# A change to a kernel

A Trainium2 kernel in raw Bass. Each change is traced through the code before it is run; then its result is given, and at the end why.

## The reference

~~~python
import numpy as np
import jax
import jax.numpy as jnp
def _softmax(x, axis=-1):
    return jax.nn.softmax(x, axis=axis)
def _gelu(x):
    return jax.nn.gelu(x, approximate=True)
def _silu(x):
    return jax.nn.silu(x)
def _sigmoid(x):
    return jax.nn.sigmoid(x)
def _layernorm(x, axis=-1, eps=1e-05):
    m = jnp.mean(x, axis=axis, keepdims=True)
    v = jnp.var(x, axis=axis, keepdims=True)
    return (x - m) / jnp.sqrt(v + eps)
def _scatter_add(tgt, idx, src, axis=0):
    return tgt.at[idx].add(src)
def _segment_sum(src, seg, n):
    return jax.ops.segment_sum(src, seg, n)
kernel_name = 'mk_adj_preln_d1_adj_r2_d2340b'
def setup_inputs(seed: int=0):
    np.random.seed(seed)
    _w = jnp.asarray
    def _rec_inputs():
        import jax
        import jax.numpy as jnp
        _gk = jax.random.key(seed)
        x = -0.0005207 + 1.001 * jax.random.normal(jax.random.fold_in(_gk, 1), (8192, 128), jnp.float32)
        _a = jax.random.bernoulli(jax.random.fold_in(_gk, 2), 0.000244141, (8192, 8192))
        _a = jnp.logical_or(_a, jnp.swapaxes(_a, -1, -2))
        _a = jnp.logical_or(_a, jnp.eye(8192, dtype=bool))
        _af = _a.astype(jnp.float32)
        _af = _af * jax.random.uniform(jax.random.fold_in(_gk, 3), (8192, 8192), jnp.float32, 0.05, 1)
        adj = _af
        return (x, adj)
    x, adj = _rec_inputs()
    def _L0_gnn_setup():
        import jax, jax.numpy as jnp
        import numpy as np
        N = 4096
        D_IN = 128
        D_OUT = 128
        key = jax.random.key(seed)
        k1, k2, k3 = jax.random.split(key, 3)
        x = jax.random.normal(k1, (N, D_IN), dtype=jnp.float32)
        adj = jax.random.uniform(k2, (N, N), dtype=jnp.float32)
        W = jax.random.normal(k3, (D_OUT, D_IN), dtype=jnp.float32) * (1.0 / np.sqrt(D_IN))
        return {'x': x, 'adj': adj, 'W': W}
    _L0_gnn_all = _L0_gnn_setup()
    _L0_gnn_in = {k: v for k, v in _L0_gnn_all.items() if k in ('W',)}
    del _L0_gnn_all
    return {'x': x, 'adj': adj, 'L0_gnn_W': _L0_gnn_in['W']}
def reference(x, adj, L0_gnn_W):
    import jax
    import jax.numpy as jnp
    def _L0_gnn_ref(x, adj, W):
        import jax, jax.numpy as jnp
        import numpy as np
        N = 4096
        D_IN = 128
        D_OUT = 128
        A_hat = adj + jnp.eye(adj.shape[0], dtype=adj.dtype)
        d_inv_sqrt = jnp.sum(A_hat, axis=1) ** (-0.5)
        A_norm = d_inv_sqrt[:, None] * A_hat * d_inv_sqrt[None, :]
        support = x @ W.T
        out = A_norm @ support
        return jax.nn.relu(out)
    h = jnp.maximum(_layernorm(x, axis=-1), 0.0)
    x = x + _L0_gnn_ref(h, adj, L0_gnn_W)
    return x
_drawn_inputs = setup_inputs
def setup_inputs(seed=0):
    import zlib
    import numpy as np
    out = dict(_drawn_inputs(seed))
    spreads = {}
    factors = {}
    for name, (base, spread) in spreads.items():
        noise = np.random.default_rng([zlib.crc32(name.encode()), seed]).standard_normal(out[name].shape)
        drawn = base * np.exp(spread * noise) if base else spread * noise
        out[name] = jnp.asarray(drawn.astype(out[name].dtype))
    for name, factor in factors.items():
        out[name] = (out[name] * factor).astype(out[name].dtype)
    return out
~~~

## The kernel

This version passes the check below.

~~~python
import concourse.bass as bass
from concourse import mybir
from contextlib import ExitStack
F32 = mybir.dt.float32
F32R = mybir.dt.float32r
ALU = mybir.AluOpType
ACT = mybir.ActivationFunctionType
AX = mybir.AxisListType
def gnn_kernel(nc: bass.Bass, x: bass.AP, adj: bass.AP, w: bass.AP, out: bass.AP):
    P = 128
    N, D = x.shape
    B = 4
    Q = P // B
    G = 512
    NB = N // G
    NT = N // P
    R = G // P
    C = G // Q
    CELL = N // B // NB
    BAND = 1
    KEPT = 3
    MOST = 3
    SLOTS = 4
    AHEAD = 3
    HALVES = 2
    TURNS = 3
    BANKS = 5
    DVE_C = 4
    FIRST = 4
    JUNKS = 3
    XC = 4
    TX = NT // XC
    EPS = 1e-5
    CHAIN_X = 6
    FAR_ROWS = NB - 1 - BAND
    THIRD_OF_ACC = {10: (0, 3, 6, 9), 6: (1, 4)}
    THIRD_OWN = (2, 5, 8, 11)
    AGAIN_ROWS = [2, 13, 5, 11, 8, 12, 0, 1, 3, 4, 6, 7, 9, 10]
    EARLY_TO = 13
    ROW_BANKS = 3
    END_BANKS = [3, 4, 1, 2, 0]
    adj_v = adj.rearrange("(bb u r) (b j) -> u b r bb j", bb=B, u=NB, b=B)
    adj_far = adj.rearrange("(bb u r) (b j) -> u r bb b j", bb=B, u=NB, b=B)
    x_v = x.rearrange("(b t r) f -> b r t f", b=B, t=NT, r=Q)
    out_v = out.rearrange("(b t r) f -> b r t f", b=B, t=NT, r=Q)
    def split(first, end):
        n = end - first
        k = -(-n // MOST)
        return [(first + n * i // k, n * (i + 1) // k - n * i // k) for i in range(k)] if n > 0 else []
    landing = []
    far, left, near, again, early = {}, {}, {}, {}, {}
    thirds = sorted(u for rows in THIRD_OF_ACC.values() for u in rows) + list(THIRD_OWN)
    next_cell = [u + BAND + 1 + (u in thirds) for u in range(FAR_ROWS)]
    began_at = list(next_cell)
    for u in range(NB):
        cells = NB - KEPT - u
        far[u] = []
        widths = [] if cells <= 0 else [cells] if cells <= MOST * B else [MOST * B, cells - MOST * B]
        for k, width in enumerate(widths):
            per = min(B, MOST * B // width)
            for bb in range(0, B, per):
                far[u].append(len(landing))
                landing.append(("far", u, bb, min(per, B - bb), NB - cells + k * MOST * B, width))
        left[u] = []
        for v, n in split(0, u):
            left[u].append(len(landing))
            landing.append(("left", u, v, n, 0, 0))
        near[u] = len(landing)
        landing.append(("near", u, u, min(KEPT, NB - u), 0, 0))
        early[u] = []
        if u <= EARLY_TO:
            for i in range(FAR_ROWS - 1, -1, -1):
                if next_cell[i] + MOST <= u:
                    early[u].append(len(landing))
                    landing.append(("again", i, next_cell[i], MOST, 0, 0))
                    next_cell[i] += MOST
    AGAIN = len(landing)
    for u in AGAIN_ROWS:
        again[u] = []
        for v, n in split(next_cell[u], NB):
            again[u].append(len(landing))
            landing.append(("again", u, v, n, 0, 0))
    slot_of = [m % SLOTS for m in range(len(landing))]
    before_in_slot, landed = [], []
    for m in range(len(landing)):
        earlier = [k for k in range(m) if slot_of[k] == slot_of[m]]
        before_in_slot.append(earlier[-1] if earlier else None)
        landed.append(16 * sum(2 * landing[k][3] if landing[k][0] == "far" else B for k in earlier + [m]))
    by_act = [sum(landing[k][0] != "again" for k in range(m + 1)) for m in range(len(landing))]
    by_dve = [sum(landing[k][0] in ("left", "near") for k in range(m + 1)) for m in range(len(landing))]
    order, began, column_at, stripe_at = [], {}, {}, {}
    def column(s):
        column_at[s] = len(order)
        for i in ([s - 2] if s - 2 in thirds else []) + list(range(max(0, s - BAND), s + 1)):
            order.append((i, s, None))
    for s in range(NB):
        stripe_at[s] = len(order)
        own = [(landing[m][1], v, m) for m in left[s] + early[s] for v in range(landing[m][2], landing[m][2] + landing[m][3])]
        before = 0 if NB - 1 - s - BAND > 4 or len(early[s - 1]) > 1 else min(FIRST, max(0, s - 1))
        order += own[:before]
        if s > 0:
            column(s - 1)
        order += own[before:]
    stripe_at[NB] = len(order)
    rest = [(u, v, m) for u in AGAIN_ROWS for m in again[u] for v in range(landing[m][2], landing[m][2] + landing[m][3])]
    order += rest[:FIRST]
    column(NB - 1)
    order += rest[FIRST:]
    place = {(u, v): n for n, (u, v, m) in enumerate(order)}
    middle = [(u, v) for u, v, m in order if u + BAND < v < began_at[u] or (m is not None and landing[m][0] == "again"
                                                                            and v < next_cell[u] and v == landing[m][2])]
    def group(u, v):
        if v <= u + BAND:
            return "row", u
        if v >= next_cell[u]:
            return "end", AGAIN_ROWS.index(u)
        return "middle", middle.index((u, v if v < began_at[u] else v - (v - began_at[u]) % MOST))
    def bank_of(g):
        kind, k = g
        return k % ROW_BANKS if kind == "row" else ROW_BANKS + k % 2 if kind == "middle" else END_BANKS[k % BANKS]
    merges_of = [max([k + 1 for k in range(len(middle)) if middle[k][0] == u], default=0) for u in range(NB)]
    first_of, last_of = {}, {}
    for n, (u, v, m) in enumerate(order):
        g = group(u, v)
        first_of.setdefault(g, n)
        last_of[g] = n
    sums_at = [stripe_at[u + 1] - MOST * len(early[u]) for u in range(NB)]
    fold_at, totals_at, scale_at = ([min(sums_at[u] + k, column_at[u]) for u in range(NB)] for k in (2, 3, 5))
    folded_by = [sum(2 if far[k] else 1 for k in range(u + 1)) for u in range(NB)]
    masked_by = [sum(2 if far[k] or k == NB - KEPT else 1 for k in range(u + 1)) for u in range(NB)]
    finals = [u for u in range(FAR_ROWS, NB)] + AGAIN_ROWS
    def last_final(n):
        return last_of[("row", finals[n]) if n < NB - FAR_ROWS else ("end", n - (NB - FAR_ROWS))]
    def combined_at(n):
        return last_final(n) + 5
    ctx = ExitStack()
    with ctx:
        def sb(name, shape, dt=F32):
            return ctx.enter_context(nc.sbuf_tensor(name, shape, dt))
        def pb(name, shape):
            return ctx.enter_context(nc.psum_tensor(name, shape, F32))
        def sem(name):
            return ctx.enter_context(nc.semaphore(name))
        ident = sb("ident", [P, P])
        fold = sb("fold", [P, B, Q])
        spread = sb("spread", [P, B, Q // R, R])
        few = sb("few", [P, Q])
        block_of = sb("block_of", [P, R])
        far_of = sb("far_of", [P, R])
        own_mask = sb("own_mask", [P, R, B])
        support = sb("support", [P, NT, D])
        acc = sb("acc", [D, FAR_ROWS, G])
        slot = [sb(f"slot{i}", [P, MOST * C * CELL]) for i in range(SLOTS)]
        kept_cell = sb("kept_cell", [P, 4, C, CELL])
        adjT = [sb(f"adjT{i}", [P, R // HALVES, G]) for i in range(TURNS)]
        junk = [sb(f"junk{i}", [P, MOST * CELL], mybir.dt.bfloat16) for i in range(JUNKS)]
        PIECES = max(len(left[u]) for u in range(NB)) + 1
        part = [sb(f"part{i}", [P, PIECES, C]) for i in range(2)]
        folded = sb("folded", [P, C])
        own_quarter = sb("own_quarter", [P, B])
        far_sum = [sb(f"far_sum{i}", [P, 2 * B]) for i in range(2)]
        by_block = sb("by_block", [P, R, C])
        far_by_block = sb("far_by_block", [P, R, B])
        sums_of = sb("sums_of", [P, R, C + B + 1])
        total = sb("total", [P, R])
        power = sb("power", [P, TX])
        dinv = sb("dinv", [P, NT])
        stats = acc[:, 4, :NT * 6].rearrange("p (t s) -> p t s", s=6)
        mean, gap, var, rstd, shift = (acc[:, 5, i * NT:(i + 1) * NT] for i in range(5))
        w_sb, wT, ones_at = (acc[:, 6, i * P:(i + 1) * P] for i in range(3))
        h = [acc[:, i, :].rearrange("p (r d) -> p r d", d=D) for i in range(2)]
        hT = [acc[:, 2 + i, :] for i in range(2)]
        last_a = kept_cell[:, 2:].rearrange("p k c j -> p (k c j)")
        fin = [last_a[:, i * G:(i + 1) * G] for i in range(2)]
        y = [last_a[:, (2 + i) * G:(3 + i) * G].rearrange("p (r d) -> p r d", d=D) for i in range(2)]
        xin = [last_a[:, (4 + i) * G:(5 + i) * G].rearrange("p (r d) -> p r d", d=D) for i in range(2)]
        o = [last_a[:, (6 + i) * G:(7 + i) * G].rearrange("p (r d) -> p r d", d=D) for i in range(2)]
        bank = [pb(f"bank{i}", [P, G]) for i in range(BANKS)]
        pre = [pb(f"pre{i}", [P, G]) for i in range(2)]
        sums_bank = pb("sums_bank", [P, R * (C + B)])
        hT_bank, sup_bank = (bank[0], bank[1]), (bank[2], bank[3])
        ld_w, ident_ok, few_ok, masks_ok, wT_ps, wT_ok = sem("ld_w"), sem("ident_ok"), sem("few_ok"), sem("masks_ok"), sem("wT_ps"), sem("wT_ok")
        ld_x = [sem(f"ld_x{i}") for i in range(XC)]
        ld_slot = [sem(f"ld_slot{i}") for i in range(SLOTS)]
        copied = sem("copied")
        stats_chain, stats_ok, var_ok, rstd_ok = sem("stats_chain"), sem("stats_ok"), sem("var_ok"), sem("rstd_ok")
        h_ok, hT_ps, hT_ok, sup_ps, sup_ok = sem("h_ok"), sem("hT_ps"), sem("hT_ok"), sem("sup_ps"), sem("sup_ok")
        act_freed, dve_freed = sem("act_freed"), sem("dve_freed")
        junk_done = sem("junk_done")
        both_far = sem("both_far")
        added_ok, few_copied = sem("added_ok"), sem("few_copied")
        folded_ok, sums_ps, masked_ok, total_ok, root_ok = (
            sem("folded_ok"), sem("sums_ps"), sem("masked_ok"), sem("total_ok"), sem("root_ok"))
        s_ready = sem("s_ready")
        t_done, used, kept_acc = sem("t_done"), sem("used"), sem("kept_acc")
        merged = sem("merged")
        act_piece = sem("act_piece")
        fin_ok, back_done, y_sum, y_ok, o_ok = sem("fin_ok"), sem("back_done"), sem("y_sum"), sem("y_ok"), sem("o_ok")
        ld_xin = [sem(f"ld_xin{i}") for i in range(2)]
        st_out = [sem(f"st_out{i}") for i in range(2)]
        block = ctx.enter_context(nc.Block())
        def piece(m):
            n = landing[m][3]
            return slot[slot_of[m]][:, :C * n * CELL].rearrange("p (c j) -> p c j", c=C)
        def far_block(m):
            kind, u, bb, n, v, cells = landing[m]
            return slot[slot_of[m]][:, :n * B * cells * CELL].rearrange("p (a k) -> p a k", a=n)
        def kept(u, v):
            if v == u:
                return kept_cell[:, 0]
            if v == u + 1:
                return kept_cell[:, 1 + u % 2]
            for first, rows in THIRD_OF_ACC.items():
                if u in rows:
                    return acc[:, first:first + C * CELL // G, :].rearrange("p a g -> p (a g)").rearrange(
                        "p (c j) -> p c j", c=C)
            return kept_cell[:, 3]
        def load_cells(queue, quarters, m):
            kind, u, v, n = landing[m][:4]
            for b in quarters:
                queue.dma_start(piece(m)[b * Q:(b + 1) * Q, :, :],
                                adj_v[u, b, :, :, v * CELL:(v + n) * CELL]).then_inc(ld_slot[slot_of[m]], 16)
        def load_far(queue, quarters, m):
            kind, u, bb, n, v, cells = landing[m]
            to = far_block(m).rearrange("p a (b j) -> p a b j", b=B)
            b0 = quarters[0]
            for a in range(n):
                queue.dma_start(to[:, a, b0:b0 + 2, :],
                                adj_far[u, :, bb + a, b0:b0 + 2, v * CELL:(v + cells) * CELL]
                                ).then_inc(ld_slot[slot_of[m]], 16)
        def transposed(n):
            return HALVES * (n + 1)
        def load_piece(queue, quarters, m):
            before = before_in_slot[m]
            if before is None:
                pass
            elif landing[before][0] == "again":
                kind, u, v, n = landing[before][:4]
                queue.wait_ge(t_done, transposed(place[u, v + n - 1]))
            else:
                queue.wait_ge(act_freed, by_act[before])
                if landing[before][0] in ("left", "near"):
                    queue.wait_ge(dve_freed, by_dve[before])
                if landing[before][0] == "near":
                    queue.wait_ge(copied, landing[before][1] + 1)
            if queue is nc.scalar:
                queue.sem_inc(act_piece, 1)
            else:
                queue.wait_ge(act_piece, m + 1)
            if landing[m][0] == "far":
                load_far(queue, quarters, m)
            else:
                load_cells(queue, quarters, m)
        def load_xin(queue, quarters, n):
            u = finals[n]
            for b in quarters:
                queue.dma_start(xin[n % 2][b * Q:(b + 1) * Q, :, :],
                                x_v[b, :, u * R:(u + 1) * R, :]).then_inc(ld_xin[n % 2], 16)
        def store(queue, quarters, n):
            u = finals[n]
            queue.wait_ge(o_ok, n + 1)
            for b in quarters:
                queue.dma_start(out_v[b, :, u * R:(u + 1) * R, :],
                                o[n % 2][b * Q:(b + 1) * Q, :, :]).then_inc(st_out[n % 2], 16)
            if n + 2 < NB:
                load_xin(queue, quarters, n + 2)
        def done_by(m):
            before = before_in_slot[m]
            if before is None or landing[before][0] != "again":
                return 0
            kind, u, v, n = landing[before][:4]
            return sum(combined_at(k) + 1 < place[u, v + n - 1] for k in range(NB))
        @block.sync
        def _(sp):
            sp.dma_start(w_sb[:], w).then_inc(ld_w, 16)
            for q in range(XC):
                for b in (0, 1):
                    sp.dma_start(support[b * Q:(b + 1) * Q, q * TX:(q + 1) * TX, :],
                                 x_v[b, :, q * TX:(q + 1) * TX, :]).then_inc(ld_x[q], 16)
            for m in range(AGAIN):
                load_piece(sp, (0, 1), m)
            stored = 0
            for m in range(AGAIN, len(landing)):
                while stored < done_by(m):
                    store(sp, (0, 1), stored)
                    stored += 1
                load_piece(sp, (0, 1), m)
                if m == AGAIN + SLOTS:
                    sp.wait_ge(t_done, transposed(column_at[NB - 1] + BAND))
                    load_xin(sp, (0, 1), 0)
                    load_xin(sp, (0, 1), 1)
            while stored < NB:
                store(sp, (0, 1), stored)
                stored += 1
            for c in range(2):
                sp.wait_ge(st_out[c], 16 * B * NB // 2)
        @block.gpsimd
        def _(pool):
            nc.gpsimd.memset(ident[:], 0.0).then_inc(ident_ok, 1)
            nc.gpsimd.memset(power[:], -0.5).then_inc(ident_ok, 1)
            nc.gpsimd.memset(far_of[:], 0.0).then_inc(ident_ok, 1)
            nc.gpsimd.memset(sums_of[:], 1.0).then_inc(ident_ok, 1)
            pool.wait_ge(ident_ok, 4)
            nc.gpsimd.affine_select(out=ident[:], in_=ident[:], compare_op=ALU.not_equal, fill=1.0, base=0,
                                    pattern=[[-1, P]], channel_multiplier=1).then_inc(ident_ok, 1)
            for b in range(B):
                pool.wait_ge(ident_ok, 5 + b)
                nc.gpsimd.memset(far_of[b * Q:(b + 1) * Q, b:b + 1], 1.0).then_inc(ident_ok, 1)
            pool.wait_ge(ident_ok, 9)
            for q in range(XC):
                pool.wait_ge(var_ok, q + 1)
                ts = slice(q * TX, (q + 1) * TX)
                nc.gpsimd.tensor_tensor(rstd[:, ts], var[:, ts], power[:], ALU.pow).then_inc(rstd_ok, 1)
                pool.wait_ge(rstd_ok, q + 1)
                nc.gpsimd.tensor_tensor(shift[:, ts], mean[:, ts], rstd[:, ts], ALU.mult).then_inc(stats_ok, 1)
            def ones_where(pattern, k):
                if k:
                    pool.wait_ge(masks_ok, k)
                nc.gpsimd.memset(ones_at[:], 0.0).then_inc(few_ok, 1)
                pool.wait_ge(few_ok, 2 * k + 1)
                nc.gpsimd.affine_select(out=ones_at[:], in_=ones_at[:], compare_op=ALU.not_equal, fill=1.0, base=0,
                                        pattern=pattern, channel_multiplier=1).then_inc(few_ok, 1)
            ones_where([[-1, Q], [-Q, B]], 0)
            ones_where([[-1, Q // R], [-Q // R, C]], 1)
            ones_where([[-Q // R, R], [-Q, B], [-1, Q // R]], 2)
            ones_where([[-1, R], [-Q, B], [-R, Q // R]], 3)
            def root(u):
                pool.wait_ge(total_ok, u + 1)
                nc.gpsimd.tensor_tensor(dinv[:, u * R:(u + 1) * R], total[:], power[:, :R], ALU.pow).then_inc(root_ok, 1)
            def copies(u):
                m = near[u]
                if u > 0:
                    pool.wait_ge(t_done, transposed(place[u - 1, u - 1]))
                if u == 1:
                    pool.wait_ge(sup_ps, NB)
                    pool.wait_ge(masks_ok, 5)
                pool.wait_ge(ld_slot[slot_of[m]], landed[m])
                for v in range(u, min(NB, u + BAND + 1 + (u in thirds))):
                    ins = nc.gpsimd.tensor_copy(kept(u, v), piece(m)[:, :, (v - u) * CELL:(v - u + 1) * CELL])
                ins.then_inc(copied, 1)
            for u in range(NB):
                copies(u)
                root(u)
            for n in range(NB):
                pool.wait_ge(ld_xin[n % 2], 16 * B * (n // 2 + 1))
                if n >= 2:
                    pool.wait_ge(st_out[n % 2], 16 * B * (n // 2))
                pool.wait_ge(y_ok, n + 1)
                nc.gpsimd.tensor_tensor(o[n % 2], y[n % 2], xin[n % 2], ALU.add).then_inc(o_ok, 1)
        @block.tensor
        def _(pe):
            pe.wait_ge(ident_ok, 9)
            pe.wait_ge(ld_w, 16)
            nc.tensor.transpose(pre[0][:, :D], w_sb[:], ident[:]).then_inc(wT_ps, 1)
            def h_transpose(b):
                pe.wait_ge(h_ok, R * (b + 1))
                for r in range(R):
                    ins = nc.tensor.transpose(hT_bank[b % 2][:, r * P:(r + 1) * P], h[b % 2][:, r, :], ident[:])
                ins.then_inc(hT_ps, 1)
            def h_product(b):
                pe.wait_ge(hT_ok, b + 1)
                if b >= 2:
                    pe.wait_ge(sup_ok, b - 1)
                for r in range(R):
                    ins = nc.tensor.matmul(sup_bank[b % 2][:, r * D:(r + 1) * D], hT[b % 2][:, r * P:(r + 1) * P], wT[:],
                                           start=True, stop=True)
                ins.then_inc(sup_ps, 1)
            pe.wait_ge(wT_ok, 1)
            h_transpose(0)
            for b in range(NB):
                if b + 1 < NB:
                    h_transpose(b + 1)
                h_product(b)
            def fold_sums(u):
                pe.wait_ge(folded_ok, folded_by[u])
                ins = nc.tensor.matmul(sums_bank[:, :R * C], spread[:].rearrange("p b g c -> p (b g c)"),
                                       by_block[:].rearrange("p t c -> p (t c)"), start=True, stop=True)
                if far[u]:
                    ins = nc.tensor.matmul(sums_bank[:, R * C:], fold[:].rearrange("p b r -> p (b r)"),
                                           far_by_block[:].rearrange("p t b -> p (t b)"), start=True, stop=True)
                ins.then_inc(sums_ps, 1)
            def rows_back(n):
                pe.wait_ge(fin_ok, n + 1)
                if n >= 2:
                    pe.wait_ge(y_sum, n - 1)
                for t in range(R):
                    ins = nc.tensor.transpose(pre[n % 2][:, t * P:(t + 1) * P], fin[n % 2][:, t * P:(t + 1) * P], ident[:])
                ins.then_inc(back_done, 1)
            def product(n):
                u, v, m = order[n]
                g = group(u, v)
                pe.wait_ge(s_ready, v + 1)
                if n == first_of[g]:
                    kind, k = g
                    if kind == "row" and k >= ROW_BANKS:
                        pe.wait_ge(kept_acc, k - ROW_BANKS + 1)
                    if kind == "middle" and k >= 2:
                        pe.wait_ge(merged, k - 1)
                    if kind == "end" and k < 2:
                        pe.wait_ge(merged, len(middle))
                    if kind == "end" and k == 2:
                        pe.wait_ge(kept_acc, FAR_ROWS)
                    if kind == "end" and k > 2:
                        pe.wait_ge(fin_ok, k - 2)
                for k in range(HALVES):
                    at = HALVES * n + k
                    pe.wait_ge(t_done, at + 1)
                    for r in range(R // HALVES):
                        t = k * R // HALVES + r
                        ins = nc.tensor.matmul(bank[bank_of(g)][:], support[:, v * R + t, :], adjT[at % TURNS][:, r, :],
                                               start=(n == first_of[g] and t == 0), stop=(n == last_of[g] and t == R - 1))
                    ins.then_inc(used, 1)
            back = 0
            for n in range(len(order)):
                if n in fold_at:
                    fold_sums(fold_at.index(n))
                product(n)
                if back < NB and n >= 4 + last_final(back):
                    rows_back(back)
                    back += 1
            while back < NB:
                rows_back(back)
                back += 1
        @block.scalar
        def _(act):
            def layernorm(b):
                act.wait_ge(stats_ok, b // (TX // R) + 1)
                if b >= 2:
                    act.wait_ge(hT_ps, b - 1)
                for r in range(R):
                    t = b * R + r
                    nc.scalar.activation(h[b % 2][:, r, :], support[:, t, :], ACT.Relu, bias=shift[:, t:t + 1],
                                         scale=rstd[:, t:t + 1]).then_inc(h_ok, 1)
            def next_piece(m):
                load_piece(act, (2, 3), m + AHEAD)
            def far_sums(m):
                u = landing[m][1]
                act.wait_ge(ld_slot[slot_of[m]], landed[m])
                next_piece(m)
                for a in range(landing[m][3]):
                    at = landing[m][2] + a + (B if landing[m][4] > u + KEPT else 0)
                    ins = nc.scalar.activation(far_block(m)[:, a, :], far_block(m)[:, a, :], ACT.Copy,
                                               accum_out=far_sum[u % 2][:, at:at + 1])
                ins.then_inc(act_freed, 1)
            def late_sums(cells, u, k, before):
                n = cells.shape[2]
                for c in range(DVE_C, C):
                    at = before * (C - DVE_C) + c - DVE_C
                    if at >= JUNKS:
                        act.wait_ge(junk_done, at - JUNKS + 1)
                    nc.scalar.activation(junk[at % JUNKS][:, :n], cells[:, c, :], ACT.Copy,
                                         accum_out=part[u % 2][:, k, c:c + 1]).then_inc(junk_done, 1)
            def left_sums(m, k, before):
                act.wait_ge(ld_slot[slot_of[m]], landed[m])
                next_piece(m)
                late_sums(piece(m), landing[m][1], k, before)
                act.wait_ge(junk_done, (before + 1) * (C - DVE_C))
                act.sem_inc(act_freed, 1)
            def keep(u):
                act.wait_ge(used, transposed(last_of["row", u]))
                nc.scalar.activation(acc[:, u, :], bank[bank_of(("row", u))][:], ACT.Copy).then_inc(kept_acc, 1)
            def relu(n):
                act.wait_ge(y_sum, n + 1)
                for r in range(R):
                    t = finals[n] * R + r
                    ins = nc.scalar.activation(y[n % 2][:, r, :], y[n % 2][:, r, :], ACT.Relu, scale=dinv[:, t:t + 1])
                ins.then_inc(y_ok, 1)
            for q in range(XC):
                for b in (2, 3):
                    act.dma_start(support[b * Q:(b + 1) * Q, q * TX:(q + 1) * TX, :],
                                  x_v[b, :, q * TX:(q + 1) * TX, :]).then_inc(ld_x[q], 16)
            for m in range(AHEAD):
                load_piece(act, (2, 3), m)
            act.wait_ge(ident_ok, 9)
            summed = 0
            for s in range(NB):
                if s >= 2:
                    act.wait_ge(total_ok, s - 1)
                if s == 0:
                    for b in range(NB):
                        layernorm(b)
                        if b % 4 == 3:
                            far_sums(far[0][b // 4])
                    for m in far[0][NB // 4:]:
                        far_sums(m)
                else:
                    for m in far[s]:
                        far_sums(m)
                for k, m in enumerate(left[s] + [near[s]]):
                    left_sums(m, k, summed)
                    summed += 1
                if s >= BAND + 1:
                    keep(s - BAND - 1)
                for m in early[s]:
                    act.wait_ge(ld_slot[slot_of[m]], landed[m])
                    next_piece(m)
            rectified = stored = 0
            for m in range(AGAIN + AHEAD, len(landing)):
                while rectified < done_by(m):
                    relu(rectified)
                    rectified += 1
                while stored < done_by(m - 1):
                    store(act, (2, 3), stored)
                    stored += 1
                load_piece(act, (2, 3), m)
                if m == AGAIN + SLOTS:
                    act.wait_ge(t_done, transposed(column_at[NB - 1] + BAND))
                    load_xin(act, (2, 3), 0)
                    load_xin(act, (2, 3), 1)
            while stored < NB:
                if rectified < NB:
                    relu(rectified)
                    rectified += 1
                store(act, (2, 3), stored)
                stored += 1
        @block.vector
        def _(dve):
            def row_statistics(q):
                dve.wait_ge(ld_x[q], 16 * B)
                for t in range(q * TX, (q + 1) * TX):
                    ins = nc.vector.bn_stats(stats[:, t, :], support[:, t, :])
                ins.then_inc(stats_chain, 1)
            def statistics(q):
                ts = slice(q * TX, (q + 1) * TX)
                done = q * CHAIN_X
                dve.wait_ge(stats_chain, done + 1)
                even, odd = stats[:, ts, 0:3], stats[:, ts, 3:6]
                nc.vector.tensor_tensor(mean[:, ts], even[:, :, 1], odd[:, :, 1], ALU.add).then_inc(stats_chain, 1)
                nc.vector.tensor_tensor(gap[:, ts], even[:, :, 1], odd[:, :, 1], ALU.subtract).then_inc(stats_chain, 1)
                nc.vector.tensor_tensor(var[:, ts], even[:, :, 2], odd[:, :, 2], ALU.add).then_inc(stats_chain, 1)
                dve.wait_ge(stats_chain, done + 3)
                nc.vector.tensor_scalar(mean[:, ts], mean[:, ts], -0.5, None, ALU.mult)
                nc.vector.scalar_tensor_tensor(out=gap[:, ts], in0=gap[:, ts], scalar=D / 4, in1=gap[:, ts],
                                               op0=ALU.mult, op1=ALU.mult).then_inc(stats_chain, 1)
                dve.wait_ge(stats_chain, done + 5)
                nc.vector.tensor_tensor(var[:, ts], var[:, ts], gap[:, ts], ALU.add).then_inc(stats_chain, 1)
                dve.wait_ge(stats_chain, done + CHAIN_X)
                nc.vector.tensor_scalar(var[:, ts], var[:, ts], 1 / D, EPS, ALU.mult, ALU.add).then_inc(var_ok, 1)
            def hT_out(b):
                dve.wait_ge(hT_ps, b + 1)
                if b >= 2:
                    dve.wait_ge(sup_ps, b - 1)
                nc.vector.tensor_copy(hT[b % 2], hT_bank[b % 2][:]).then_inc(hT_ok, 1)
            def support_out(b):
                dve.wait_ge(sup_ps, b + 1)
                nc.vector.tensor_copy(support[:, b * R:(b + 1) * R, :].rearrange("p a f -> p (a f)"),
                                      sup_bank[b % 2][:]).then_inc(sup_ok, 1)
            def masks():
                dve.wait_ge(few_ok, 2)
                nc.vector.tensor_reduce(few[:], ones_at[:].rearrange("p (r b) -> p r b", b=B), AX.X, ALU.add).then_inc(masks_ok, 1)
                dve.wait_ge(masks_ok, 1)
                nc.vector.tensor_copy(fold[:], few[:].unsqueeze(1).to_broadcast([P, B, Q])).then_inc(few_copied, 1)
                dve.wait_ge(few_ok, 4)
                dve.wait_ge(few_copied, 1)
                nc.vector.tensor_reduce(few[:, :Q // R], ones_at[:].rearrange("p (g k) -> p g k", k=C), AX.X,
                                        ALU.add).then_inc(masks_ok, 1)
                dve.wait_ge(masks_ok, 2)
                for b in range(B):
                    ins = nc.vector.tensor_copy(spread[:, b, :, :], few[:, :Q // R].unsqueeze(2).to_broadcast([P, Q // R, R]))
                ins.then_inc(few_copied, 1)
                dve.wait_ge(few_ok, 6)
                nc.vector.tensor_reduce(block_of[:], ones_at[:].rearrange("p (t k) -> p t k", t=R), AX.X, ALU.add).then_inc(masks_ok, 1)
                dve.wait_ge(few_ok, 8)
                nc.vector.tensor_reduce(own_mask[:].rearrange("p c b -> p (c b)"),
                                        ones_at[:].rearrange("p (c g) -> p c g", g=Q // R), AX.X, ALU.add).then_inc(masks_ok, 1)
                dve.wait_ge(masks_ok, 4)
                nc.vector.tensor_reduce(own_quarter[:], own_mask[:].rearrange("p c b -> p b c"), AX.X,
                                        ALU.add).then_inc(masks_ok, 1)
                dve.wait_ge(masks_ok, 5)
                dve.wait_ge(few_copied, 2)
            def early_sums(cells, u, k, most):
                return nc.vector.tensor_reduce(part[u % 2][:, k, :most], cells[:, :most, :], AX.X, ALU.add)
            def transposes(n):
                u, v, m = order[n]
                if m is None:
                    dve.wait_ge(copied, u + 1)
                    cells = kept(u, v)
                else:
                    dve.wait_ge(ld_slot[slot_of[m]], landed[m])
                    off = (v - landing[m][2]) * CELL
                    cells = piece(m)[:, :, off:off + CELL]
                for k in range(HALVES):
                    at = HALVES * n + k
                    if at >= TURNS:
                        dve.wait_ge(used, at - TURNS + 1)
                    half = cells[:, :, k * CELL // HALVES:(k + 1) * CELL // HALVES]
                    nc.vector.transpose(adjT[at % TURNS][:].rearrange("p t (c i) -> p t c i", i=Q),
                                        half.rearrange("p c (t r) -> p t c r", r=Q)).then_inc(t_done, 1)
                if m is not None and v == landing[m][2] + landing[m][3] - 1:
                    if landing[m][0] == "left":
                        early_sums(piece(m), u, left[u].index(m), DVE_C).then_inc(dve_freed, 1)
            def merge(k):
                u = middle[k][0]
                dve.wait_ge(used, transposed(last_of["middle", k]))
                dve.wait_ge(kept_acc, u + 1)
                if k > 0:
                    dve.wait_ge(merged, k)
                nc.vector.tensor_tensor(acc[:, u, :], bank[bank_of(("middle", k))][:], acc[:, u, :], ALU.add).then_inc(merged, 1)
            def kept_sums(u):
                m = near[u]
                dve.wait_ge(ld_slot[slot_of[m]], landed[m])
                early_sums(piece(m), u, len(left[u]), DVE_C).then_inc(dve_freed, 1)
            def fold_parts(u):
                count = len(left[u]) + 1
                dve.wait_ge(act_freed, by_act[near[u]])
                dve.wait_ge(dve_freed, by_dve[near[u]])
                nc.vector.tensor_reduce(folded[:], part[u % 2][:, :count, :].rearrange("p k c -> p c k"),
                                        AX.X, ALU.add).then_inc(added_ok, 1)
                if far[u] and landing[far[u][-1]][4] > u + KEPT:
                    nc.vector.tensor_tensor(far_sum[u % 2][:, :B], far_sum[u % 2][:, :B], far_sum[u % 2][:, B:],
                                            ALU.add).then_inc(both_far, 1)
                    dve.wait_ge(both_far, u + 1)
                if far[u]:
                    nc.vector.tensor_tensor(far_by_block[:], far_sum[u % 2][:, :B].unsqueeze(1).to_broadcast([P, R, B]),
                                            far_of[:].unsqueeze(2).to_broadcast([P, R, B]), ALU.mult).then_inc(folded_ok, 1)
                dve.wait_ge(added_ok, u + 1)
                nc.vector.tensor_tensor(by_block[:], folded[:].unsqueeze(1).to_broadcast([P, R, C]),
                                        block_of[:].unsqueeze(2).to_broadcast([P, R, C]), ALU.mult).then_inc(folded_ok, 1)
            def totals(u):
                dve.wait_ge(sums_ps, u + 1)
                own = own_mask[:].rearrange("p c b -> p (c b)").unsqueeze(1).to_broadcast([P, R, C])
                ins = nc.vector.tensor_tensor(sums_of[:, :, :C], sums_bank[:, :R * C].rearrange("p (t c) -> p t c", t=R), own,
                                              ALU.mult)
                if far[u]:
                    ins.then_inc(masked_ok, 1)
                    quarter = own_quarter[:].unsqueeze(1).to_broadcast([P, R, B])
                    ins = nc.vector.tensor_tensor(sums_of[:, :, C:C + B], sums_bank[:, R * C:].rearrange("p (t b) -> p t b", t=R),
                                                  quarter, ALU.mult)
                elif u == NB - KEPT:
                    ins.then_inc(masked_ok, 1)
                    ins = nc.vector.memset(sums_of[:, :, C:C + B], 0.0)
                ins.then_inc(masked_ok, 1)
                dve.wait_ge(masked_ok, masked_by[u])
                nc.vector.tensor_reduce(total[:], sums_of[:], AX.X, ALU.add).then_inc(total_ok, 1)
            def scale_support(u):
                dve.wait_ge(root_ok, u + 1)
                for r in range(R):
                    t = u * R + r
                    ins = nc.vector.tensor_scalar(support[:, t, :], support[:, t, :], dinv[:, t:t + 1], None, ALU.mult)
                ins.then_inc(s_ready, 1)
            def by_tile(block):
                return block[:].rearrange("p (c b t g) -> p c b t g", c=R, b=B, t=R)
            def finish(n):
                u = finals[n]
                to = fin[n % 2].rearrange("p (t b g c) -> p c b t g", c=R, b=B, t=R)
                if n == 0:
                    dve.wait_ge(t_done, transposed(column_at[NB - 1] + BAND))
                if n >= 2:
                    dve.wait_ge(back_done, n - 1)
                if n < NB - FAR_ROWS:
                    dve.wait_ge(used, transposed(last_of["row", u]))
                    for cc in range(R):
                        ins = nc.vector.tensor_copy(to[:, cc], by_tile(bank[bank_of(("row", u))])[:, cc])
                    ins.then_inc(fin_ok, 1)
                else:
                    dve.wait_ge(used, transposed(last_final(n)))
                    dve.wait_ge(kept_acc, u + 1)
                    if merges_of[u]:
                        dve.wait_ge(merged, merges_of[u])
                    for cc in range(R):
                        ins = nc.vector.tensor_tensor(to[:, cc], by_tile(bank[bank_of(("end", n - (NB - FAR_ROWS)))])[:, cc],
                                                      by_tile(acc[:, u, :])[:, cc], ALU.add)
                    ins.then_inc(fin_ok, 1)
            def combine(n):
                u = finals[n]
                dve.wait_ge(back_done, n + 1)
                if n >= 2:
                    dve.wait_ge(o_ok, n - 1)
                nc.vector.tensor_tensor(y[n % 2], pre[n % 2][:].rearrange("p (r d) -> p r d", d=D),
                                        support[:, u * R:(u + 1) * R, :], ALU.add).then_inc(y_sum, 1)
            dve.wait_ge(wT_ps, 1)
            nc.vector.tensor_copy(wT[:], pre[0][:, :D]).then_inc(wT_ok, 1)
            for q in range(XC):
                row_statistics(q)
                statistics(q)
            for b in range(NB):
                hT_out(b)
                if b > 0:
                    support_out(b - 1)
            support_out(NB - 1)
            masks()
            dve.wait_ge(ident_ok, 9)
            finished = combined = joined = 0
            for n in range(len(order)):
                for u in range(NB):
                    if n == sums_at[u]:
                        kept_sums(u)
                    if n == fold_at[u]:
                        fold_parts(u)
                    if n == totals_at[u]:
                        totals(u)
                    if n == scale_at[u]:
                        scale_support(u)
                transposes(n)
                if joined < len(middle) and n >= 2 + last_of["middle", joined]:
                    merge(joined)
                    joined += 1
                if n >= stripe_at[NB]:
                    if combined < finished and n >= combined_at(combined):
                        combine(combined)
                        combined += 1
                    if finished < NB and n >= 2 + last_final(finished):
                        finish(finished)
                        finished += 1
            while combined < NB:
                if finished < NB:
                    finish(finished)
                    finished += 1
                combine(combined)
                combined += 1
_INS = ['x', 'adj', 'L0_gnn_W']
_OUTS = [((8192, 128), 'float32')]
def kernel(**inputs):
    import numpy as _np
    import concourse.bacc as _bacc
    from concourse import mybir as _mybir
    from concourse.bass_utils import run_bass_kernel_spmd as _run
    nc = _bacc.Bacc("TRN2", target_bir_lowering=False, num_devices=1)
    arrays, args = {}, []
    for name in _INS:
        a = _np.ascontiguousarray(inputs[name])
        arrays[f"in_{name}_dram"] = a
        args.append(nc.dram_tensor(f"in_{name}_dram", a.shape, _mybir.dt.from_np(a.dtype), kind="ExternalInput").ap())
    for i, (shape, dtype) in enumerate(_OUTS):
        dt = _mybir.dt.from_np(_np.dtype(dtype))
        args.append(nc.dram_tensor(f"out_{i}_dram", shape, dt, kind="ExternalOutput").ap())
    gnn_kernel(nc, *args)
    r = _run(nc, [arrays], core_ids=[0])
    got = tuple(r.results[0][f"out_{i}_dram"] for i in range(len(_OUTS)))
    return got[0]
~~~

## The check

Each version is built for the chip and then run in the instruction-level simulator with its race detector on. The run must end, and the outputs must be finite and agree with the reference within bounds. A version can fail by a data race, a semaphore race, a deadlock, NaN or inf, wrong values, a read of memory that it has not written, or a refusal by the build. The simulator fills memory that was never written with NaN and refuses most reads of bytes that still belong to an earlier tile.

## Change 1, to the kernel above

~~~diff
--- before.py
+++ after.py
@@ -34,8 +34,9 @@
     CHAIN_X = 6
     FAR_ROWS = NB - 1 - BAND
     THIRD_OF_ACC = {10: (0, 3, 6, 9), 6: (1, 4)}
-    THIRD_OWN = (2, 5, 8, 11)
-    AGAIN_ROWS = [2, 13, 5, 11, 8, 12, 0, 1, 3, 4, 6, 7, 9, 10]
+    THIRD_OWN = (2, 5)
+    SPLIT_FROM = 8
+    AGAIN_ROWS = [2, 13, 5, 12, 0, 11, 3, 1, 6, 4, 7, 8, 9, 10]
     EARLY_TO = 13
     ROW_BANKS = 3
     END_BANKS = [3, 4, 1, 2, 0]
@@ -126,6 +127,8 @@
         last_of[g] = n
     sums_at = [stripe_at[u + 1] - MOST * len(early[u]) for u in range(NB)]
     fold_at, totals_at, scale_at = ([min(sums_at[u] + k, column_at[u]) for u in range(NB)] for k in (2, 3, 5))
+    busy = {n for u in range(NB) for n in range(sums_at[u], scale_at[u] + 2)}
+    parted = [n for n in range(stripe_at[SPLIT_FROM + 1], len(order)) if order[n][1] >= SPLIT_FROM and n not in busy]
     folded_by = [sum(2 if far[k] else 1 for k in range(u + 1)) for u in range(NB)]
     masked_by = [sum(2 if far[k] or k == NB - KEPT else 1 for k in range(u + 1)) for u in range(NB)]
     finals = [u for u in range(FAR_ROWS, NB)] + AGAIN_ROWS
@@ -133,6 +136,8 @@
         return last_of[("row", finals[n]) if n < NB - FAR_ROWS else ("end", n - (NB - FAR_ROWS))]
     def combined_at(n):
         return last_final(n) + 5
+    def added_at(n):
+        return combined_at(n) + 4
     ctx = ExitStack()
     with ctx:
         def sb(name, shape, dt=F32):
@@ -144,15 +149,17 @@
         ident = sb("ident", [P, P])
         fold = sb("fold", [P, B, Q])
         spread = sb("spread", [P, B, Q // R, R])
-        few = sb("few", [P, Q])
         block_of = sb("block_of", [P, R])
         far_of = sb("far_of", [P, R])
         own_mask = sb("own_mask", [P, R, B])
         support = sb("support", [P, NT, D])
         acc = sb("acc", [D, FAR_ROWS, G])
         slot = [sb(f"slot{i}", [P, MOST * C * CELL]) for i in range(SLOTS)]
-        kept_cell = sb("kept_cell", [P, 4, C, CELL])
-        adjT = [sb(f"adjT{i}", [P, R // HALVES, G]) for i in range(TURNS)]
+        with nc.sbuf_tensor("kept_cell", [P, 4, C, CELL], F32) as kept_cell, nc.sbuf_tensor("adjT", [P, TURNS, R // HALVES, G], F32) as turns:
+            adjT = [turns[:, i] for i in range(TURNS)]
+        kept_twice = sb("kept_low", [P, 3, C, CELL])
+        s_parts = sb("s_parts", [P, C * CELL // (2 * D), 2, D], F32R)
+        low = sb("low", [P, TURNS, R // HALVES, G], F32R)
         junk = [sb(f"junk{i}", [P, MOST * CELL], mybir.dt.bfloat16) for i in range(JUNKS)]
         PIECES = max(len(left[u]) for u in range(NB)) + 1
         part = [sb(f"part{i}", [P, PIECES, C]) for i in range(2)]
@@ -168,9 +175,11 @@
         stats = acc[:, 4, :NT * 6].rearrange("p (t s) -> p t s", s=6)
         mean, gap, var, rstd, shift = (acc[:, 5, i * NT:(i + 1) * NT] for i in range(5))
         w_sb, wT, ones_at = (acc[:, 6, i * P:(i + 1) * P] for i in range(3))
+        few = acc[:, 6, 3 * P:3 * P + Q]
         h = [acc[:, i, :].rearrange("p (r d) -> p r d", d=D) for i in range(2)]
         hT = [acc[:, 2 + i, :] for i in range(2)]
-        last_a = kept_cell[:, 2:].rearrange("p k c j -> p (k c j)")
+        high = sb("high", [P, G], F32R)
+        last_a = kept_cell[:, :2].rearrange("p k c j -> p (k c j)")
         fin = [last_a[:, i * G:(i + 1) * G] for i in range(2)]
         y = [last_a[:, (2 + i) * G:(3 + i) * G].rearrange("p (r d) -> p r d", d=D) for i in range(2)]
         xin = [last_a[:, (4 + i) * G:(5 + i) * G].rearrange("p (r d) -> p r d", d=D) for i in range(2)]
@@ -183,6 +192,7 @@
         ld_x = [sem(f"ld_x{i}") for i in range(XC)]
         ld_slot = [sem(f"ld_slot{i}") for i in range(SLOTS)]
         copied = sem("copied")
+        high_ok, low_ok, s_high, s_parted = sem("high_ok"), sem("low_ok"), sem("s_high"), sem("s_parted")
         stats_chain, stats_ok, var_ok, rstd_ok = sem("stats_chain"), sem("stats_ok"), sem("var_ok"), sem("rstd_ok")
         h_ok, hT_ps, hT_ok, sup_ps, sup_ok = sem("h_ok"), sem("hT_ps"), sem("hT_ok"), sem("sup_ps"), sem("sup_ok")
         act_freed, dve_freed = sem("act_freed"), sem("dve_freed")
@@ -264,12 +274,12 @@
                                 o[n % 2][b * Q:(b + 1) * Q, :, :]).then_inc(st_out[n % 2], 16)
             if n + 2 < NB:
                 load_xin(queue, quarters, n + 2)
-        def done_by(m):
+        def done_by(m, at):
             before = before_in_slot[m]
             if before is None or landing[before][0] != "again":
                 return 0
             kind, u, v, n = landing[before][:4]
-            return sum(combined_at(k) + 1 < place[u, v + n - 1] for k in range(NB))
+            return sum(at(k) + 1 < place[u, v + n - 1] for k in range(NB))
         @block.sync
         def _(sp):
             sp.dma_start(w_sb[:], w).then_inc(ld_w, 16)
@@ -281,7 +291,7 @@
                 load_piece(sp, (0, 1), m)
             stored = 0
             for m in range(AGAIN, len(landing)):
-                while stored < done_by(m):
+                while stored < done_by(m, added_at):
                     store(sp, (0, 1), stored)
                     stored += 1
                 load_piece(sp, (0, 1), m)
@@ -338,15 +348,47 @@
                 for v in range(u, min(NB, u + BAND + 1 + (u in thirds))):
                     ins = nc.gpsimd.tensor_copy(kept(u, v), piece(m)[:, :, (v - u) * CELL:(v - u + 1) * CELL])
                 ins.then_inc(copied, 1)
-            for u in range(NB):
-                copies(u)
-                root(u)
-            for n in range(NB):
+            def part_support(u):
+                pool.wait_ge(s_ready, u + 1)
+                if u == SPLIT_FROM:
+                    pool.wait_ge(t_done, transposed(place[THIRD_OWN[-1], THIRD_OWN[-1] + 2]))
+                tile, k = support[:, u * R + R - 1, :], u - SPLIT_FROM
+                nc.gpsimd.tensor_copy(s_parts[:, k, 0, :], tile).then_inc(s_high, 1)
+                pool.wait_ge(s_high, k + 1)
+                nc.gpsimd.tensor_tensor(s_parts[:, k, 1, :], tile, s_parts[:, k, 0, :].bitcast(F32),
+                                        ALU.subtract).then_inc(s_parted, 1)
+            def part_tile(n):
+                k = parted.index(n)
+                tile = adjT[(HALVES * n + 1) % TURNS][:, R // HALVES - 1, :]
+                pool.wait_ge(t_done, transposed(n))
+                if k > 0:
+                    pool.wait_ge(used, transposed(parted[k - 1]))
+                nc.gpsimd.tensor_copy(high[:], tile).then_inc(high_ok, 1)
+                pool.wait_ge(high_ok, k + 1)
+                nc.gpsimd.tensor_tensor(low[:, (HALVES * n + 1) % TURNS, R // HALVES - 1, :], tile, high[:].bitcast(F32), ALU.subtract).then_inc(low_ok, 1)
+            def add_x(n):
                 pool.wait_ge(ld_xin[n % 2], 16 * B * (n // 2 + 1))
                 if n >= 2:
                     pool.wait_ge(st_out[n % 2], 16 * B * (n // 2))
                 pool.wait_ge(y_ok, n + 1)
                 nc.gpsimd.tensor_tensor(o[n % 2], y[n % 2], xin[n % 2], ALU.add).then_inc(o_ok, 1)
+            added = 0
+            for n in range(len(order)):
+                for u in range(NB):
+                    if n == sums_at[u]:
+                        copies(u)
+                    if n == totals_at[u]:
+                        root(u)
+                    if n == scale_at[u] and u >= SPLIT_FROM:
+                        part_support(u)
+                if n in parted:
+                    part_tile(n)
+                if added < NB and n >= added_at(added):
+                    add_x(added)
+                    added += 1
+            while added < NB:
+                add_x(added)
+                added += 1
         @block.tensor
         def _(pe):
             pe.wait_ge(ident_ok, 9)
@@ -407,8 +449,17 @@
                     pe.wait_ge(t_done, at + 1)
                     for r in range(R // HALVES):
                         t = k * R // HALVES + r
-                        ins = nc.tensor.matmul(bank[bank_of(g)][:], support[:, v * R + t, :], adjT[at % TURNS][:, r, :],
-                                               start=(n == first_of[g] and t == 0), stop=(n == last_of[g] and t == R - 1))
+                        last = n == last_of[g] and t == R - 1
+                        if n in parted and t == R - 1:
+                            pe.wait_ge(s_parted, v - SPLIT_FROM + 1)
+                            pe.wait_ge(low_ok, parted.index(n) + 1)
+                            s_hi, s_lo = (s_parts[:, v - SPLIT_FROM, i, :] for i in range(2))
+                            nc.tensor.matmul(bank[bank_of(g)][:], s_hi, high[:], start=False, stop=False)
+                            nc.tensor.matmul(bank[bank_of(g)][:], s_lo, high[:], start=False, stop=False)
+                            ins = nc.tensor.matmul(bank[bank_of(g)][:], s_hi, low[:, at % TURNS, r, :], start=False, stop=last)
+                        else:
+                            ins = nc.tensor.matmul(bank[bank_of(g)][:], support[:, v * R + t, :], adjT[at % TURNS][:, r, :],
+                                                   start=(n == first_of[g] and t == 0), stop=last)
                     ins.then_inc(used, 1)
             back = 0
             for n in range(len(order)):
@@ -496,10 +547,10 @@
                     next_piece(m)
             rectified = stored = 0
             for m in range(AGAIN + AHEAD, len(landing)):
-                while rectified < done_by(m):
+                while rectified < done_by(m, combined_at):
                     relu(rectified)
                     rectified += 1
-                while stored < done_by(m - 1):
+                while stored < done_by(m - 1, added_at):
                     store(act, (2, 3), stored)
                     stored += 1
                 load_piece(act, (2, 3), m)
@@ -584,7 +635,7 @@
                     if at >= TURNS:
                         dve.wait_ge(used, at - TURNS + 1)
                     half = cells[:, :, k * CELL // HALVES:(k + 1) * CELL // HALVES]
-                    nc.vector.transpose(adjT[at % TURNS][:].rearrange("p t (c i) -> p t c i", i=Q),
+                    nc.vector.transpose(adjT[at % TURNS].rearrange("p t (c i) -> p t c i", i=Q),
                                         half.rearrange("p c (t r) -> p t c r", r=Q)).then_inc(t_done, 1)
                 if m is not None and v == landing[m][2] + landing[m][3] - 1:
                     if landing[m][0] == "left":
~~~

### Trace

Step 1. Hunks in order.
- Constants: `THIRD_OWN` loses 8 and 11, `SPLIT_FROM = 8` is new, `AGAIN_ROWS` is reordered.
- `busy` and `parted` choose which order positions get a split tile; `added_at(n) = combined_at(n) + 4` is new.
- SBUF: `few` moves into `acc` row 6. `kept_cell` and `adjT` sit in a closed `with`, and `kept_low`, `s_parts`, `low` are allocated after it. `high` is added; `last_a` moves to cells 0 and 1.
- Semaphores `high_ok, low_ok, s_high, s_parted` are new.
- `done_by` takes a schedule; sp and act stores use `added_at`.
- The GpSimd loop walks `order`, mixing `copies`, `root`, `part_support`, `part_tile`, `add_x`.
- PE issues three float32r matmuls for t = 3 of a parted position; `adjT` loses `[:]`.

Step 2. Geometry. N=8192 gives NB=16, R=4, C=16, CELL=128, so one cell is 2048 floats, 8 KiB. The closed block is 32768 + 12288 bytes. After it, `kept_low` is 24576, `s_parts` is 8×2×128×4 = 8192, `low` is 12288. If the freed space is reused in stack order, `s_parts` covers `kept_cell[:, 3]` and `low` covers `adjT` byte for byte. Nothing uses `kept_low`, so it only holds the place.

Step 3. Does it fit in about 208 KiB? Large: support 32768, acc 28672, slots 98304, kept/adjT 45056, summing to 204800. Small, old: ident, fold, spread 1536; few 128; block_of, far_of, own_mask 96; junk 2304; part 768; folded, own_quarter, far_sum 144; by_block, far_by_block 320; sums_of 336; total, power, dinv 336: 5968. The old sum is 210768. The change is +2048 for `high` and −128 for `few`: 212688, which leaves about 100 bytes. It fits on these figures; any further builder reservation is not printed.

Step 4. Is `few` at `acc[:, 6, 384:416]` overwritten early? Row 6 holds w_sb, wT and ones_at below 384. `copies(1)` writes `acc[6:10]` after `pool.wait_ge(masks_ok, 5)`. The last reader of `few` is the spread copy, issued on VectorE before the instruction that raises `masks_ok` to 5, and the Trainium skill's PSUM page calls VectorE's queue strict FIFO. No fault found.

Step 5. `s_parts` against kept cell 3: the last third there is (5,7), and `part_support(8)` waits `t_done` for `place[5, 7]`. Indices k = 0..7 fit 8 places. PE waits `s_parted, v - SPLIT_FROM + 1`. Closed by those waits.

Step 6. `part_tile(n)`: it waits `t_done` for both halves, then `used` of the previous parted position before rewriting `high`. `low` overwrites the same tile in place. PE reads it after `low_ok`. VectorE rewrites that turn at half 2n+4, which needs `used` ≥ 2n+2, raised after the three matmuls. No race. None of the three carries start, and t = 0 is always an ordinary matmul, so the group's first flag stays.

Step 7. `last_a` on cells 0 and 1: the last transposes there are (14,15) and (15,15). `finish(0)` and both first `load_xin` wait `transposed(column_at[NB - 1] + BAND)`, which covers both.

Step 8. Early pieces by hand. Row 2 starts at next_cell 5, goes to 8 at u=8 and 11 at u=11, and stops because 14 > 13. Row 8 now starts at 10 and reaches 13 at u=13, so early[13] has three pieces. early[12] has four, so the slot ring carries such a run already. Row 2's end group has v = 11..15, five cells.

Step 9. Does GpSimd's new program order fit VectorE's? Earlier stripes: `copies(u)` at `sums_at[u]` and `root(u)` at `totals_at[u]` come after part_tiles of smaller n only, and VectorE needs them at the same n or later. Fine.

The tail: call S = stripe_at[16].
- S..S+3: row 2, v = 11..14.
- column(15): (14,15) at S+4, (15,15) at S+5.
- S+6: (2,15); S+7: (13,15); S+8..S+12: row 5, v = 11..15.

So last_final(0) = S+4, last_final(1) = S+5, last_final(2) = S+6. `combined_at` gives S+9, S+10, S+11. `added_at(0)` = S+9+4 = S+13.

Step 10. VectorE: `finish` runs 0..3 at S+6..S+9, so `combined < finished` holds. `combine(0)` follows `transposes(S+9)`, `combine(1)` follows S+10, `combine(2)` follows S+11. `combine(2)` holds `if n >= 2: dve.wait_ge(o_ok, n - 1)`, so o_ok ≥ 1. Only `add_x` increments `o_ok`.

Step 11. Where is `add_x(0)` on GpSimd? It runs at the first n with `n >= added_at(added)`, n = S+13, after `part_tile` of S+12 and of S+13 if those are parted. `sums_at[15]` = S and `scale_at[15]` = min(S+5, S+4) = S+4, so `busy` ends at S+5. Position S+12 has v = 15 ≥ 8 and is past stripe_at[9], hence parted. `part_tile(S+12)` begins with `pool.wait_ge(t_done, transposed(n))`, which is 2(S+13).

Step 12. The cycle: VectorE has issued transposes up to S+11, so `t_done` stands at 2(S+12), and VectorE waits in `combine(2)` for o_ok = 1. GpSimd waits in `part_tile(S+12)` for two more `t_done`. Only VectorE raises `t_done`, only GpSimd raises `o_ok`. Could another path release either? ScalarE's relu(0) raises `y_ok`, which only lets `add_x` run later; PE raises `used` and `back_done`, neither of which is the missing value. The old code had no such coupling: after the roots, GpSimd ran its output adds without waiting for any position.

Step 13. Remaining places. The stores under `added_at` follow the same late schedule and only join the stall. float32r operands are all written under float32r names (`high`, `low`, `s_parts`), each by a GpSimd SBUF-to-SBUF instruction; the Trainium skill states no rule on how float32r matmul operands must be written.

Step 14. Weighing. Aliasing, waits and space close on the printed lines; the build carries a small residual risk from the margin of about 100 bytes and the float32r operands. The cycle in step 12 depends on program order alone and is met on every schedule. The forecast is a hang in the tail: VectorE in `combine(2)` and GpSimd in `part_tile(S+12)` waiting on each other.

Verdict before the run: it deadlocks (chance of passing: 6 in 100).

### Result

The version deadlocked.

~~~text
DeadlockException: Deadlock detected!
simulate(): machine quiescent with 18 timeline(s) still parked — deadlock:
  Core 0: DVE waits for PL, PL waits for DVE.
  Core 0: DVE is stuck at I-8379 (TensorTensor, kernel.py:720): o_ok (Sem149) is 0 and must be >= 1. PL I-1201 (TensorTensor, kernel.py:374) would add 1, but comes 7 instructions after I-1190, where PL is stuck; 15 more instructions would add to it.
  Core 0: PL is stuck at I-1190 (EventSemaphore, just before kernel.py:366): t_done (Sem140) is 434 and must be >= 436. DVE I-8382 (StreamTranspose, kernel.py:638) would add 1, but comes 2 instructions after I-8379, where DVE is stuck; 77 more instructions would add to it.
  Core 0: ACT is stuck at I-6424 (EventSemaphore, just before kernel.py:231): t_done (Sem140) is 434 and must be >= 436. DVE I-8382 (StreamTranspose, kernel.py:638) would add 1, but comes 2 instructions after I-8379, where DVE is stuck; 77 more instructions would add to it.
  Core 0: SP is stuck at I-612 (EventSemaphore, just before kernel.py:231): t_done (Sem140) is 434 and must be >= 436. DVE I-8382 (StreamTranspose, kernel.py:638) would add 1, but comes 2 instructions after I-8379, where DVE is stuck; 77 more instructions would add
~~~

## Trying a fix

Step 12 found this. `o_ok` at 0 is VectorE in `combine(2)`; `t_done` at 434 against 436 is GpSimd in `part_tile(217)`, with S = 205. `add_x(0)` sits at 218 by `added_at`; it must come by 216, where `combine(2)` stands, so the offset 4 is the fault.

~~~diff
--- before.py
+++ after.py
@@ -138,5 +138,5 @@
         return last_final(n) + 5
     def added_at(n):
-        return combined_at(n) + 4
+        return combined_at(n) + 1
     ctx = ExitStack()
     with ctx:
~~~

`add_x(0)` and `add_x(1)` now stand at S+10 and S+11, before `combine(2)` and `combine(3)` at S+11 and S+12; later gaps are wider. ScalarE's store of 0 follows the load waiting for S+12, which needs only `part_tile(S+10)`, while `add_x(2)` stands at S+12. Recounting the other stores finds no cycle. SBUF use is unchanged. The remaining risk is a race or a value fault in the tail that the hang hid. Chance of passing: 86 in 100.

The patched version passed the check.

The run confirms that the simulated tail now ends with correct values; the patched version was not run on a chip. The patch cures the fault, because `add_x(0)` now precedes the `part_tile` that held it. It keeps the split products and gives up some slack: GpSimd may wait for `y_ok` up to three positions earlier. `combined_at(n) + 2` would also meet the bound set by `combine`, though it was not run. The wait for S+12 needs more than `part_tile(S+10)`: VectorE must first pass `combine(2)`, which needs `add_x(0)`. That add stands at S+10, so the conclusion holds.

## Why change 1 failed

The rule comes from the code: `combine(n)` holds `if n >= 2: dve.wait_ge(o_ok, n - 1)`, so `add_x(n - 2)` must stand on GpSimd before any `part_tile` whose position lies past that `combine`. In the passing kernel the same wait stood, but GpSimd's output adds came after all roots with no `t_done` wait between them.

VectorE and GpSimd each take their own stream in order, so a chip should hang as well (inferred, not run).

The trace in hindsight. The forecast was right, and the cause is the one reported. Steps 10 to 12 decided it, and they hold. The 39 positions left after 216 make 78 increments: the one named in the message and its 77 more. The byte total of 212688, the early pieces and the tail order also recount.

The patched version settles, for the build, the doubts on the margin of about 100 bytes and the float32r operands, and, for the simulator only, those on the overlays of `s_parts`, `low` and `few`. Step 2 rested on stack-order reuse of the freed space, which no printed line states, and step 13 left the float32r matmul rule open.

To carry over. When work that another engine waits for is moved into a position-ordered loop with its own waits on that engine, compare the position where it is issued with the position where the other engine blocks on it, for every blocking trip.
